# A change to a kernel

A Trainium2 kernel in raw Bass. Each change is traced through the code before it is run; then its result is given, and at the end why.

## The inputs

The reference program's inputs, by name, type and shape:

~~~text
x: float32 [128, 128, 256]
ctx_1024: float32 [128, 128, 256]
mask_1x1xSxS2_ik1: int32 [1, 1, 128, 128]
L0_attn_Wq: float32 [256, 256]
L0_attn_bq: float32 [256]
L0_attn_Wk: float32 [256, 256]
L0_attn_bk: float32 [256]
L0_attn_Wv: float32 [256, 256]
L0_attn_bv: float32 [256]
L0_attn_Wo: float32 [256, 256]
L0_attn_bo: float32 [256]
L0_xattn_wq_w: float32 [256, 256]
L0_xattn_wq_b: float32 [256]
L0_xattn_wk_w: float32 [256, 256]
L0_xattn_wk_b: float32 [256]
L0_xattn_wv_w: float32 [256, 256]
L0_xattn_wv_b: float32 [256]
L0_xattn_wo_w: float32 [256, 256]
L0_xattn_wo_b: float32 [256]
L0_ffn_W_fc: float32 [1024, 256]
L0_ffn_ln_w: float32 [1024]
L0_ffn_ln_b: float32 [1024]
L0_ffn_W_proj: float32 [256, 1024]
~~~

## The kernel

This version passes the check below. Parts that the changes do not touch are left out, as marked.

~~~python
from contextlib import ExitStack
import concourse.bass as bass
from concourse import mybir
F32, F16, BF16, I32 = mybir.dt.float32, mybir.dt.float16, mybir.dt.bfloat16, mybir.dt.int32
ALU = mybir.AluOpType
ACT = mybir.ActivationFunctionType
AX = mybir.AxisListType
P = 128
B, S, D = 128, 128, 256
H = 16
HD = D // H
F = 1024
G = 4
NG = B // G
T = G * S
KT = D // P
FT = F // P
PAIRS = H // 2
HALF = 64
# ... lines 20 to 23 left out
BLOCKS = S // VW
WS = 8.0
# ... lines 26 to 28 left out
GAMMA_EPS = 1e-6
MASKED = 1e-9
NEG = -1e30
HI, LO = 0, 1
# ... lines 33 to 39 stand in the diff
    def __init__(self, x, ctx, mask, sWq, sbq, sWk, sbk, sWv, sbv, sWo, sbo,
                 xWq, xbq, xWk, xbk, xWv, xbv, xWo, xbo, Wfc, lnw, lnb, Wp):
# ... lines 42 to 45 left out
        self.Wfc, self.lnw, self.lnb, self.Wp = Wfc, lnw, lnb, Wp
# ... lines 47 to 54 stand in the diff
        self.s2B = sb("s2B", [P, D])
        self.c2B = sb("c2B", [P, D])
        self.ident = sb("ident", [P, P])
# ... lines 58 to 69 left out
def allocators(nc, stack, program):
    sb = lambda name, shape, dt=F32: stack.enter_context(nc.sbuf_tensor(name, shape, dt))
    ps = lambda name, shape, dt=F32: stack.enter_context(nc.psum_tensor(name, shape, dt))
    sem = lambda name: program.enter_context(nc.semaphore(name))
    return sb, ps, sem
def wait(engine, sem, count):
    if not isinstance(count, int) or count > 0:
        engine.wait_ge(sem, count)
# ... lines 78 to 100 stand in the diff
            mlp.unrolled(sp, lambda i: mlp.sync(sp, i))
            mlp.await_stores(sp)
# ... lines 103 to 111 stand in the diff
        @block.scalar
        def _(act):
# ... lines 114 to 123 stand in the diff
        @block.vector
        def _(dve):
# ... lines 126 to 170 stand in the diff
        ones = sb("ones", [P, P])
# ... lines 172 to 208 stand in the diff
                act.dma_start(bcol[:, n], b.rearrange("(m p) -> p m", p=P), allow_slow_non_contiguous=True).then_inc(bias_in, 16)
            for n, b in enumerate(ins.v_biases):
# ... lines 211 to 217 stand in the diff
                nc.gpsimd.memset(t[:, :], 0.0).then_inc(zeroed, 1)
# ... lines 219 to 223 left out
            nc.gpsimd.memset(ones[:, :], 1.0).then_inc(zeroed, 1)
# ... lines 225 to 228 left out
            for r in range(2):
                if r:
                    pool.wait_ge(consts, 3)
                nc.gpsimd.affine_select(out=sh.sel[:, :, :], in_=sh.sel[:, :, :], compare_op=ALU.not_equal, fill=SHIFT,
                                        base=-(HALF * r + STEP - 1), pattern=[[-2 * STEP, FT // 2], [-STEP * FT, KT]],
                                        channel_multiplier=1).then_inc(consts, 1)
        def turn_weights(pe):
            pe.wait_ge(consts, 2)
# ... lines 237 to 243 stand in the diff
                elif n == 7:
                    pe.wait_ge(bv_split, 2)
                pe.wait_ge(w_in[n], 16)
                for mt in range(KT):
                    for kt in range(KT):
# ... lines 249 to 259 stand in the diff
            for n, w in enumerate(ORDER):
                act.wait_ge(w_T, n + 1)
                nc.scalar.activation(WT[:, w, HI], bank[:, TURN[n], :].rearrange("p (k o) -> p k o", k=KT),
                                     ACT.Copy, scale=WS).then_inc(w_hi, 1)
            act.wait_ge(w_lo, 1)
        def mask_parts(dve):
            dve.wait_ge(mask_in, 16)
# ... lines 267 to 272 left out
            for n in range(2):
                half = slice(HALF * n, HALF * (n + 1))
                nc.vector.tensor_copy(maskc2[:, n], maskc[:, half].unsqueeze(1).broadcast_to([P, 2, HALF]))
                nc.vector.tensor_copy(ident2[:, n], ident[:, half].unsqueeze(1).broadcast_to([P, 2, HALF])).then_inc(dup_done, 1)
# ... lines 277 to 280 left out
        def weights_low(dve):
# ... lines 282 to 288 stand in the diff
                    for o in range(2):
# ... lines 290 to 293 left out
                        last.then_inc(order_done, 1)
                if n == 6:
# ... lines 296 to 298 left out
                    last.then_inc(bv_split, 1)
                    dve.wait_ge(bv_split, 1)
                    for c in range(2 * KT):
                        last = nc.vector.tensor_tensor(bvB[:, LO, c], bank[:, TURN[7], c:c + 1].broadcast_to([P, P]), bvB[:, HI, c], ALU.subtract)
                    last.then_inc(bv_split, 1)
                dve.wait_ge(w_hi, n + 1)
# ... lines 305 to 312 stand in the diff
                half = slice(HALF * n, HALF * (n + 1))
                for h in range(2):
                    nc.vector.tensor_copy(pick[half, h, HALF * h:HALF * (h + 1)], ident[half, half])
            dve.wait_ge(cnt_done, 1)
            nc.vector.tensor_scalar(mfloor[:, :], cntW[:, :], 0.0, NEG, ALU.is_le, ALU.mult).then_inc(cnt_done, 1)
            for jq in range(4):
                for block in range(BLOCKS):
                    nc.vector.tensor_scalar(cntL[VW * jq:VW * (jq + 1), block:block + 1], cntW[VW * block:VW * (block + 1), :], WS, None,
# ... lines 321 to 326 stand in the diff
                for h in range(2):
# ... lines 328 to 351 stand in the diff
            nc.tensor.transpose(bank[:, 5, 0:S], maskc[:, :], ident[:, :])
            for n, (rows, cols) in enumerate(((ident2, maskc), (maskc2, ident))):
                for h in range(2):
                    at = (2 * n + h) * S
                    last = nc.tensor.matmul(bank[:, 4, at:at + S], rows[:, h].rearrange("p a c -> p (a c)"), cols[:, :], start=True, stop=True)
# ... lines 357 to 425 stand in the diff
    def __init__(self, cross, g, n):
        self.cross, self.g, self.n, self.k = cross, g, n, n // 2
        self.wq, self.wk, self.wv, self.wo = range(4 if cross else 0, 8 if cross else 4)
        self.which = 1 if cross else 0
# ... lines 430 to 432 left out
        self.src = sb(n + "_src", [P, G, D])
# ... lines 434 to 439 left out
        self.xb = sb(n + "_xb", [P, 2, G, D])
# ... lines 441 to 445 left out
        self.loaded = sem(n + "_loaded")
        self.stats_done = sem(n + "_stats_done")
        self.moments = sem(n + "_moments")
        self.var_ready = sem(n + "_var_ready")
        self.rstd_ready = sem(n + "_rstd_ready")
        self.nmean_ready = sem(n + "_nmean_ready")
        self.nmr_ready = sem(n + "_nmr_ready")
        self.xn_ready = sem(n + "_xn_ready")
        self.xb_ready = sem(n + "_xb_ready")
# ... lines 455 to 459 left out
        self.qk_lo = sem(n + "_qk_lo")
# ... lines 461 to 482 left out
def attention(nc, program, ins, sh, x1_dram, x2_dram, prep):
    x_groups = ins.x.rearrange("(n b) s d -> n s b d", b=G)
# ... lines 485 to 493 left out
    with ExitStack() as stack:
        sb, ps, sem = allocators(nc, stack, program)
# ... lines 496 to 501 stand in the diff
        odd_stk = sb("odd_stk", [P, 2, 2, FT // 2, KT, T], F16)
        even.stk, odd.stk = even_stk, odd_stk
        att = sb("att", [P, KT, T])
# ... lines 505 to 516 stand in the diff
        pbank = ps("product_bank", [P, 2, 512])
# ... lines 518 to 524 left out
        def stored_by(job):
            return stored if job.cross else x1_stored
# ... lines 527 to 532 stand in the diff
        def slots(program, first, last):
            for n in range(first, last):
                program(Slot(n))
        def stacked_by(count):
            return 16 * (STACK_DMAS * count + min(count, 2))
        def stack_rows(sp, ch, job, block):
            ring = job.k % 2
            parts, done, count = ((slice(1, 3), ch.qk_hi, 4), (slice(0, 3, 2), ch.qk_lo, 2), (slice(1, 4, 2), ch.qk_lo, 4))[block]
            sp.wait_ge(done, 4 * job.k + count)
            for j in range(FT // 2):
                rows = slice(2 * HD * j, 2 * HD * (j + 1))
                sp.dma_start(ch.stk[block::STEP, ring, :, j], qk[rows, parts]).then_inc(ch.stacked, 16)
            if block == 0:
# ... lines 546 to 552 stand in the diff
                             transpose=True).then_inc(done, 16)
# ... lines 554 to 569 left out
            def load():
                if s.load:
                    source = (x1_groups if s.load.cross else x_groups)[s.load.g]
                    if s.load.cross:
                        sp.wait_ge(x1_stored, 16 * (s.load.g + 1))
                    wait(sp, a.xb_ready, s.load.k)
                    sp.dma_start(a.src[:, :, :], source).then_inc(a.loaded, 16)
# ... lines 577 to 586 left out
            def maxima():
                if s.max:
                    sp.wait_ge(a.mT_out, s.max.k + 1)
                    sp.dma_start(a.stk[STEP - 1::2 * STEP, s.max.k % 2, 0].rearrange("p j k t -> p (j k) t"),
                                 a.negmT[:, :].unsqueeze(1).broadcast_to([H, FT, T])).then_inc(a.m_in, 16)
            turn_context()
            stacks(0)
            stacks(1)
# ... lines 595 to 603 stand in the diff
                pool.wait_ge(hi_ready, count)
                nc.gpsimd.tensor_tensor(out, src, hi, ALU.subtract).then_inc(lo_ready, 1)
# ... lines 606 to 611 left out
            def low_norm():
                if s.norm:
                    low(xs[:, LO], xn[:, :, :], xs[:, HI], a.xs_hi, a.xs_lo, s.norm.k + 1)
            def residual():
# ... lines 616 to 627 stand in the diff
                    nc.gpsimd.tensor_tensor(a.xb[:, s.norm.k % 2], a.src[:, :, :], bias, ALU.add).then_inc(a.xb_ready, 1)
            def deviations():
                if s.mom:
                    pool.wait_ge(b.moments, s.mom.k + 1)
                    nc.gpsimd.tensor_tensor(b.ve[:, :], b.mv[:, :, 1], sh.eps[:, :], ALU.add).then_inc(b.var_ready, 1)
                    nc.gpsimd.tensor_tensor(b.nmean[:, :], b.mv[:, :, 0], sh.mone[:, :].broadcast_to([P, G]), ALU.mult).then_inc(b.nmean_ready, 1)
                    pool.wait_ge(b.var_ready, s.mom.k + 1)
                    wait(pool, b.xn_ready, s.mom.k)
                    nc.gpsimd.tensor_tensor(b.rstd[:, :], b.ve[:, :], sh.mhalf[:, :], ALU.pow).then_inc(b.rstd_ready, 1)
                    pool.wait_ge(b.nmean_ready, s.mom.k + 1)
                    pool.wait_ge(b.rstd_ready, s.mom.k + 1)
                    nc.gpsimd.tensor_tensor(b.nmr[:, :], b.nmean[:, :], b.rstd[:, :], ALU.mult).then_inc(b.nmr_ready, 1)
            low_context()
# ... lines 641 to 647 stand in the diff
            act = nc.scalar
# ... lines 649 to 652 left out
            def tile(n):
                if s.proj:
# ... lines 655 to 657 left out
                    act.activation(qk[:, 1 + n // 2, n % 2], pbank[:, n % 2], ACT.Identity,
                                   bias=sh.bcol[:, 2 * s.proj.which + n // 2, n % 2:n % 2 + 1]).then_inc(b.qk_hi, 1)
# ... lines 660 to 736 left out
            values_out(1)
# ... lines 738 to 746 stand in the diff
                    g, eight = divmod(m, 2)
                    dve.tensor_reduce(a.mx[:, g * H:(g + 1) * H].rearrange("p (r e j) -> p r e j", r=2, e=2)[:, :, eight],
                                      sbank[:, :, :].rearrange("p r (j k) -> p r j k", j=4), AX.X, ALU.max).then_inc(a.max_done, 1)
            def tile(n):
                if s.proj:
                    dve.wait_ge(b.qk_hi, 4 * s.proj.k + n + 1)
# ... lines 753 to 767 left out
            def outputs(ch, job, qd):
# ... lines 769 to 789 left out
                kt, side = divmod(qd, 2)
                to = att[:, kt].rearrange("p (b t c) -> p b t c", b=G, t=BLOCKS)[:, :, :, HD * side:HD * (side + 1)]
# ... lines 792 to 796 left out
            def negate():
                if s.max:
                    dve.wait_ge(a.max_done, 8 * s.max.k + 8)
                    if s.max.cross:
                        dve.scalar_tensor_tensor(a.negm[:, :], a.mx[:, :], sh.mfloor[:, :], sh.mshift[:, :].broadcast_to([P, G * H]), ALU.max, ALU.mult).then_inc(a.negm_ready, 1)
                    else:
                        dve.tensor_tensor(a.negm[:, :], a.mx[:, :], sh.mshift[:, :].broadcast_to([P, G * H]), ALU.mult).then_inc(a.negm_ready, 1)
            def masked_arguments():
# ... lines 805 to 822 stand in the diff
            else:
                masked_values()
                outputs(a, s.out, 3)
# ... lines 826 to 851 stand in the diff
                for h in range(2):
# ... lines 853 to 906 left out
            def tile(n):
                if s.proj is None:
                    return
                k = s.proj.k
# ... lines 911 to 917 stand in the diff
                    elif s.max:
                        pe.wait_ge(a.qk_lo, 4 * s.max.k + 4)
                else:
                    pe.wait_ge(b.qk_lo, 4 * k + n - 1)
                if n == 2 and s.proj.cross:
                    pe.wait_ge(c_turned, 16 * (s.proj.g + 1))
# ... lines 924 to 991 left out
            tile(3)
# ... lines 993 to 998 stand in the diff
            products(0, 1)
# ... lines 1000 to 1013 left out
            masked_values()
# ... lines 1015 to 1020 stand in the diff
            sp.wait_ge(primed, count)
        def prime_queries(dve, ch, ring, consts):
            dve.wait_ge(consts, 4)
            dve.tensor_copy(ch.stk[:, ring, 1], sh.sel[:, :, :].unsqueeze(3).broadcast_to([P, FT // 2, KT, T])).then_inc(primed, 1)
        def prime_values(dve, ch):
# ... lines 1026 to 1037 stand in the diff
    STEPS = 2 * G
    TURN_BANK = (0, 1, 2, 0, 1, 2, 0, 1)
    with ExitStack() as stack:
        sb, ps, sem = allocators(nc, stack, program)
        src = sb("ffn_src", [P, 2, G, D])
# ... lines 1043 to 1056 left out
        hnmr = sb("hnmr", [P, G])
# ... lines 1058 to 1068 stand in the diff
        xhi_ready, xlo_ready, x_turned = sem("ffn_xhi_ready"), sem("ffn_xlo_ready"), sem("ffn_x_turned")
# ... lines 1070 to 1163 left out
        def dve_body(i):
# ... lines 1165 to 1172 left out
            for half in range(2):
                k = 2 * i + half
                n, q, f = k + 1, k - 1, k - 2
                for s in range(STEPS):
# ... lines 1177 to 1206 left out
                    if s > 3 and here(n + 1):
                        if s == 4:
                            dve.wait_ge(loaded[half], 16 * ((n + 1) // 2 + 1) if isinstance(n, int) else 16 * (i + 2))
                        dve.bn_stats(stats[:, s - 4], src[:, half, s - 4]).then_inc(stats_done, 1)
        def pe_body(i):
            pe = nc.tensor
            def second(q, t):
                pe.wait_ge(glo_ready, 8 * q + t + 1)
                for b in range(G):
# ... lines 1216 to 1222 stand in the diff
            for half in range(2):
                k = 2 * i + half
                n, q, f = k + 1, k - 1, k - 2
                for s in range(STEPS):
                    if here(q):
                        if s == 0:
                            pe.wait_ge(hid_ready, 8 * (q + 1))
                        wait(pe, glo_ready, 8 * q + s - (2 if s > 2 else (5 if s == 2 else 1)))
# ... lines 1231 to 1233 left out
                    if s == 0 and here(f):
                        second(f, FT - 1)
# ... lines 1236 to 1246 stand in the diff
                        for t in ((), (), (0,), (1,), (2,), (3,), (4,), (5, 6))[s]:
                            second(q, t)
        def load_first(sp):
# ... lines 1250 to 1255 stand in the diff
            for i in range(1, NG // 2 + 1):
# ... lines 1257 to 1260 left out
        part = Program()
        part.steps, part.unrolled, part.load_first, part.await_stores = steps, unrolled, load_first, await_stores
        part.sync, part.gpsimd, part.scalar, part.vector, part.tensor = sp_body, pool_body, act_body, dve_body, pe_body
# ... lines 1264 to 1282 left out
~~~

## The check

Each version is built for the chip and then run in the instruction-level simulator with its race detector on. The run must end, and the outputs must be finite and agree with the reference within bounds. A version can fail by a data race, a semaphore race, a deadlock, NaN or inf, wrong values, a read of memory that it has not written, or a refusal by the build. The simulator fills memory that was never written with NaN and refuses most reads of bytes that still belong to an earlier tile.

## Change 1, to the kernel above

~~~diff
--- before.py
+++ after.py
@@ -33,7 +33,8 @@
 SPLITS = ((HI, HI), (LO, HI), (HI, LO))
 SQ, SK, SV, SO, XQ, XK, XV, XO = range(8)
 STACK_DMAS = 3 * FT // 2 + 1
-PREPARED = 29600
+PREPARED = 33775
+PREPARED_LATE = 528
 LEAD = 6
 CTX_RINGS = 3
 class Inputs:
@@ -47,8 +48,6 @@
 class Shared:
     def __init__(self, sb):
         self.WT = sb("WT", [P, 8, 2, KT, D], F16)
-        self.wfcT = sb("wfcT", [P, KT, F], F16)
-        self.wpT = sb("wpT", [P, FT, D], F16)
         self.bcol = sb("bcol", [P, 4, KT])
         self.boB = sb("boB", [P, 2, D])
         self.lnwc = sb("lnwc", [P, FT])
@@ -78,23 +77,32 @@
 def decoder_layer_kernel(nc, ins, out):
     x1_dram = nc.dram_tensor("x1_scratch", (B, S, D), F32, kind="Internal").ap()
     x2_dram = nc.dram_tensor("x2_scratch", (B, S, D), F32, kind="Internal").ap()
+    wfc_dram = nc.dram_tensor("wfc_scratch", (P, KT * F), F16, kind="Internal").ap()
+    wp_dram = nc.dram_tensor("wp_scratch", (P, FT * D), F16, kind="Internal").ap()
     with ExitStack() as stack, nc.Block() as block:
         sb, _, _ = allocators(nc, stack, stack)
         sh = Shared(sb)
-        prep = setup(nc, stack, ins, sh)
+        prep = setup(nc, stack, ins, sh, wfc_dram, wp_dram)
         att = attention(nc, stack, ins, sh, x1_dram, x2_dram, prep)
-        mlp = ffn(nc, stack, sh, x2_dram, out, att)
+        mlp = ffn(nc, stack, sh, x2_dram, out, att, wfc_dram, wp_dram)
         LAST = 2 * NG
         @block.sync
         def _(sp):
             att.load_first(sp)
-            prep.load_weights(sp)
-            att.slots(lambda s: att.sync(sp, s), -3, -1)
+            prep.load_weights(sp, 0, 2)
+            att.slots(lambda s: att.sync(sp, s), -3, -2)
+            prep.load_weights(sp, 2, 8)
+            att.slots(lambda s: att.sync(sp, s, loads=False), -2, -1)
+            prep.load_ffn(sp)
             att.await_primed(sp, 1)
-            att.slots(lambda s: att.sync(sp, s), -1, 0)
+            att.slots(lambda s: att.sync(sp, s, loads=False), -1, 0)
+            att.load_second(sp)
             att.await_primed(sp, 8)
+            att.slots(lambda s: att.sync(sp, s, prep.turn_made), 0, 1)
+            att.slots(lambda s: att.sync(sp, s), 1, 2)
+            prep.store_made(sp)
             att.load_context(sp)
-            att.slots(lambda s: att.sync(sp, s), 0, LAST)
+            att.slots(lambda s: att.sync(sp, s), 2, LAST)
             mlp.load_first(sp)
             mlp.sync(sp, -1)
             att.slots(lambda s: att.sync(sp, s), LAST, LAST + 2)
@@ -103,9 +111,8 @@
         @block.gpsimd
         def _(pool):
             prep.constants(pool)
-            att.slots(lambda s: att.gpsimd(pool, s), -3, -2)
-            att.slots(lambda s: att.gpsimd(pool, s, prep.bo_done), -2, -1)
-            att.slots(lambda s: att.gpsimd(pool, s), -1, LAST)
+            att.slots(lambda s: att.gpsimd(pool, s, prep.bo_done), -3, 0)
+            att.slots(lambda s: att.gpsimd(pool, s), 0, LAST)
             mlp.gpsimd(-1)
             att.slots(lambda s: att.gpsimd(pool, s), LAST, LAST + 2)
             mlp.steps(pool, mlp.gpsimd)
@@ -114,10 +121,11 @@
             prep.load_small(act)
             att.slots(att.scalar, -3, -1)
             prep.weights_high(act)
+            att.slots(att.scalar, -1, 0)
             prep.magnitudes(act)
-            att.slots(att.scalar, -1, 0)
+            att.slots(att.scalar, 0, 1)
             prep.projection_out(act)
-            att.slots(att.scalar, 0, LAST)
+            att.slots(att.scalar, 1, LAST)
             mlp.scalar(-1)
             att.slots(att.scalar, LAST, LAST + 2)
             mlp.steps(act, mlp.scalar)
@@ -126,45 +134,45 @@
             att.prime_queries(dve, att.even, 0, prep.consts)
             att.slots(att.vector, -3, -2)
             prep.mask_parts(dve)
+            att.prime_queries(dve, att.odd, 0, prep.consts)
             att.slots(att.vector, -2, -1)
             prep.weights_low(dve)
-            prep.ternary(dve)
-            att.slots(att.vector, -1, 0)
+            att.slots(lambda s: att.vector(s, late=True), -1, 0)
+            prep.bias_out(dve)
+            prep.mask_out(dve)
+            att.prime_values(dve, att.even)
+            att.prime_queries(dve, att.even, 1, prep.consts)
+            att.prime_values(dve, att.odd)
+            att.prime_queries(dve, att.odd, 1, prep.consts)
+            att.slots(lambda s: att.vector(s, prep.ternary, first=True), 0, 1)
+            att.slots(lambda s: att.vector(s, prep.tables_out), 1, 2)
             prep.mask_tables(dve)
-            prep.tables(dve)
-            prep.ternary_out(dve)
-            prep.tables_out(dve)
-            att.prime_values(dve, att.even)
-            att.prime_queries(dve, att.odd, 0, prep.consts)
-            att.prime_queries(dve, att.even, 1, prep.consts)
-            att.prime_queries(dve, att.odd, 1, prep.consts)
-            att.prime_values(dve, att.odd)
-            att.slots(att.vector, 0, LAST)
+            att.slots(att.vector, 2, LAST)
             mlp.vector(-1)
             att.slots(att.vector, LAST, LAST + 2)
             mlp.steps(dve, mlp.vector)
         @block.tensor
         def _(pe):
             prep.turn_weights(pe)
+            att.slots(att.tensor, -3, 0)
+            prep.bias_products(pe)
+            prep.mask_products(pe)
             prep.total(pe)
-            att.slots(att.tensor, -3, 0)
-            prep.mask_products(pe)
-            prep.turn_ternary(pe, att.even.qk_lo)
-            prep.table_products(pe)
-            prep.await_tables(pe)
-            att.slots(att.tensor, 0, LAST + 2)
+            att.slots(att.tensor, 0, 1)
+            prep.await_masks(pe)
+            att.slots(lambda s: att.tensor(s, prep.table_products), 1, 2)
+            att.slots(att.tensor, 2, LAST + 2)
             mlp.steps(pe, mlp.tensor)
 class Program:
     pass
-def setup(nc, program, ins, sh):
-    WT, wfcT, wpT, bcol, boB, c2B, s2B = sh.WT, sh.wfcT, sh.wpT, sh.bcol, sh.boB, sh.c2B, sh.s2B
+def setup(nc, program, ins, sh, wfc_dram, wp_dram):
+    WT, bcol, boB, c2B, s2B = sh.WT, sh.bcol, sh.boB, sh.c2B, sh.s2B
     ident, ident16, pick, mhalf = sh.ident, sh.ident16, sh.pick, sh.mhalf
     maskB, maskBT, maskcT, cntL, mfloor = sh.maskB, sh.maskBT, sh.maskcT, sh.cntL, sh.mfloor
     with ExitStack() as stack:
         sb, ps, sem = allocators(nc, stack, program)
         held = sb("held_for_attention", [P, PREPARED])
         fnat = sb("fnat", [P, 2, F * KT])
-        neg = sb("neg", [P, F * KT])
         lnb_col = sb("lnb_col", [P, FT])
         bv_col = sb("bv_col", [P, 2 * KT])
         bvB = sb("bvB", [P, 2, 2 * KT, P], F16)
@@ -172,37 +180,53 @@
         asum = sb("asum", [P, 2])
         thr = sb("thr", [P, 2])
         nthr = sb("nthr", [P, 2])
-        cntW = sb("cntW", [P, 1])
         imask = sb("imask", [P, S], I32)
         maskc = sb("maskc", [P, S])
         maskc2 = sb("maskc2", [P, 2, 2, HALF])
         ident2 = sb("ident2", [P, 2, 2, HALF])
+        identO = sb("identO", [P, P])
+        held_late = sb("held_for_outputs", [P, PREPARED_LATE])
         wnat = sb("wnat", [P, 8, KT, D])
-        wout = sb("wout", [P, 2, KT, D])
-        wpT32 = wnat[:, 0:4].rearrange("p w k d -> p (w k) d")
+        wpT = sb("wpT_made", [P, FT, D], F16)
+        neg = sb("neg", [P, F * KT])
+        cntW = sb("cntW", [P, 1])
+        tern = wnat[:, 0:4].rearrange("p w k d -> p (w k d)").bitcast(F16).rearrange("p (n e) -> p n e", n=2)
         lnB = wnat[:, 4:6].rearrange("p w k (a c) -> p (w k a) c", c=P)
-        identO = sb("identO", [P, P])
+        wfcT = wnat[:, 6:8].rearrange("p w k d -> p (w k d)").bitcast(F16)
+        wout = neg[:, 0:2 * KT * D].rearrange("p (n k d) -> p n k d", n=2, k=KT)
+        wpT32 = neg[:, :].rearrange("p (t d) -> p t d", t=FT)
         bank = ps("setup_bank", [P, 8, 512])
         w_in = [sem("w_in%d" % n) for n in range(8)]
-        f_in, bias_in, lnb_in, lnw_in, mask_in = sem("f_in"), sem("bias_in"), sem("lnb_in"), sem("lnw_in"), sem("mask_in")
+        f_in, bias_in, mask_in = sem("f_in"), sem("bias_in"), sem("mask_in")
         zeroed, consts = sem("zeroed"), sem("consts")
         w_T, w_hi, w_lo = sem("w_T"), sem("w_hi"), sem("w_lo")
-        abs_done, total_done, gamma_done, thr_done = sem("abs_done"), sem("total_done"), sem("gamma_done"), sem("thr_done")
+        abs_done, total_done, thr_done = sem("abs_done"), sem("total_done"), sem("thr_done")
         neg_done, tern_done = sem("neg_done"), sem("tern_done")
-        fc_T, fc_out, pj_T, pj_out = sem("fc_T"), sem("fc_out"), sem("pj_T"), sem("pj_out")
+        made_turned, pj_out = sem("made_turned"), sem("pj_out")
         lnb_done, c2_mm, c2_done = sem("lnb_done"), sem("c2_mm"), sem("c2_done")
         dup_done, m_mm, m_out = sem("dup_done"), sem("m_mm"), sem("m_out")
         m_done, cnt_done = sem("m_done"), sem("cnt_done")
-        bv_turned, order_done, bv_split, bo_mm, bo_done = sem("bv_turned"), sem("order_done"), sem("bv_split"), sem("bo_mm"), sem("bo_done")
+        made_stored, bv_turned, order_done, bv_split, bo_mm, bo_done = sem("made_stored"), sem("bv_turned"), sem("order_done"), sem("bv_split"), sem("bo_mm"), sem("bo_done")
         ORDER = (SQ, SK, SV, XQ, XK, XV, SO, XO)
         TURN = (6, 7, 0, 1, 2, 3, 4, 5)
-        PROJECTION = (6, 0)
-        def load_weights(sp):
-            for n, w in enumerate(ORDER):
+        def load_weights(sp, first, last):
+            for n in range(first, last):
+                w = ORDER[n]
                 sp.dma_start(wnat[:, w], ins.weights[w].rearrange("(m p) i -> p m i", p=P)).then_inc(w_in[n], 16)
+        def load_ffn(sp):
             sp.dma_start(fnat[:, 0], ins.Wfc.rearrange("(t p) d -> p t d", p=P)).then_inc(f_in, 16)
             sp.dma_start(fnat[:, 1], ins.Wp.rearrange("(t p) h -> p t h", p=P)).then_inc(f_in, 16)
-            sp.dma_start(lnb_col[:, :], ins.lnb.rearrange("(t p) -> p t", p=P), allow_slow_non_contiguous=True).then_inc(lnb_in, 16)
+            sp.dma_start(lnb_col[:, :], ins.lnb.rearrange("(t p) -> p t", p=P), allow_slow_non_contiguous=True).then_inc(f_in, 16)
+        def turn_made(sp):
+            sp.wait_ge(tern_done, 1)
+            sp.dma_start(wfcT.rearrange("p (a s) -> p a s", s=P), tern[:, 0], transpose=True).then_inc(made_turned, 16)
+            sp.wait_ge(tern_done, 2)
+            sp.dma_start(wpT[:, :, :].rearrange("p t (m s) -> p (t m) s", s=P), tern[:, 1], transpose=True).then_inc(made_turned, 16)
+        def store_made(sp):
+            sp.wait_ge(made_turned, 32)
+            sp.dma_start(wfc_dram, wfcT).then_inc(made_stored, 16)
+            sp.dma_start(wp_dram, wpT[:, :, :].rearrange("p t d -> p (t d)")).then_inc(made_stored, 16)
+            sp.wait_ge(made_stored, 32)
         def load_small(act):
             act.dma_start(imask[:, :], ins.mask[0, 0]).then_inc(mask_in, 16)
             for n, b in enumerate(ins.qk_biases):
@@ -211,7 +235,7 @@
                 act.dma_start(bv_col[:, n * KT:(n + 1) * KT], b.rearrange("(m p) -> p m", p=P), allow_slow_non_contiguous=True).then_inc(bias_in, 16)
             for n in range(2):
                 act.dma_start(boB[:, n], ins.o_biases[n].partition_broadcast(P)).then_inc(bias_in, 16)
-            act.dma_start(sh.lnwc[:, :], ins.lnw.rearrange("(t p) -> p t", p=P), allow_slow_non_contiguous=True).then_inc(lnw_in, 16)
+            act.dma_start(sh.lnwc[:, :], ins.lnw.rearrange("(t p) -> p t", p=P), allow_slow_non_contiguous=True).then_inc(bias_in, 16)
         def constants(pool):
             nc.gpsimd.memset(sh.sel[:, :, :], 0.0).then_inc(zeroed, 1)
             for t in (ident, ident16):
@@ -237,7 +261,7 @@
             for n, w in enumerate(ORDER):
                 if n == 4:
                     pe.wait_ge(order_done, 1)
-                    pe.wait_ge(bias_in, 16 * 8)
+                    pe.wait_ge(bias_in, 16 * 9)
                     nc.tensor.matmul(bank[:, TURN[7], 0:2 * KT], identO[:, :], bv_col[:, :], start=True, stop=True).then_inc(bv_turned, 1)
                 elif n == 6:
                     pe.wait_ge(order_done, 3)
@@ -249,11 +273,12 @@
                         features = wout[:, n - 6, mt, kt * P:(kt + 1) * P] if n > 5 else wnat[:, w, mt, kt * P:(kt + 1) * P]
                         last = nc.tensor.transpose(bank[:, TURN[n], kt * D + mt * P:kt * D + (mt + 1) * P], features, ident[:, :])
                 last.then_inc(w_T, 1)
+        def bias_products(pe):
             pe.wait_ge(w_lo, 8)
             for n, wo in enumerate((SO, XO)):
                 for m, (a, wp) in enumerate(SPLITS):
                     for kt in range(KT):
-                        last = nc.tensor.matmul(bank[:, 0, n * D:(n + 1) * D], bvB[:, a, n * KT + kt], WT[:, wo, wp, kt],
+                        last = nc.tensor.matmul(bank[:, 3, n * D:(n + 1) * D], bvB[:, a, n * KT + kt], WT[:, wo, wp, kt],
                                                 start=(m == 0 and kt == 0), stop=(m == 2 and kt == KT - 1))
             last.then_inc(bo_mm, 1)
         def weights_high(act):
@@ -282,7 +307,7 @@
             for side in range(2):
                 last = nc.vector.tensor_copy(by_quads(identO[:, :], side), by_heads(ident[:, :], side))
             last.then_inc(order_done, 1)
-            dve.wait_ge(bias_in, 16 * 8)
+            dve.wait_ge(bias_in, 16 * 9)
             nc.vector.tensor_scalar(bcol[:, :, :], bcol[:, :, :], WS, None, ALU.mult)
             for n, w in enumerate(ORDER):
                 if n == 4:
@@ -305,8 +330,9 @@
                 nc.vector.scalar_tensor_tensor(WT[:, w, LO].rearrange("p k o -> p (k o)"), bank[:, TURN[n], :], WS,
                                                WT[:, w, HI].rearrange("p k o -> p (k o)"),
                                                ALU.mult, ALU.subtract).then_inc(w_lo, 1)
+        def bias_out(dve):
             dve.wait_ge(bo_mm, 1)
-            nc.vector.scalar_tensor_tensor(boB[:, :, :].rearrange("p n d -> p (n d)"), bank[:, 0, :], 1.0 / WS,
+            nc.vector.scalar_tensor_tensor(boB[:, :, :].rearrange("p n d -> p (n d)"), bank[:, 3, :], 1.0 / WS,
                                            boB[:, :, :].rearrange("p n d -> p (n d)"), ALU.mult, ALU.add).then_inc(bo_done, 1)
         def mask_tables(dve):
             for n in range(2):
@@ -321,6 +347,7 @@
                                             ALU.mult).then_inc(cnt_done, 1)
             dve.wait_ge(cnt_done, 2)
             nc.vector.tensor_scalar(mfloor[:, :], mfloor[:, :], MASKED * HD ** 0.5 * SHIFT, None, ALU.add).then_inc(cnt_done, 1)
+        def mask_out(dve):
             dve.wait_ge(m_mm, 1)
             nc.vector.tensor_copy(maskcT[:, :], bank[:, 5, 0:S])
             for n, to in enumerate((maskB, maskBT)):
@@ -328,24 +355,30 @@
                     at = (2 * n + h) * S
                     last = nc.vector.tensor_scalar(to[:, h], bank[:, 4, at:at + S], NEG, None, ALU.mult)
             last.then_inc(m_out, 1)
-        def ternary(dve):
-            dve.wait_ge(total_done, 1)
-            nc.vector.tensor_scalar(thr[:, :], bank[:, 0, 0:2], 1.0 / (F * D), GAMMA_EPS, ALU.mult, ALU.add).then_inc(gamma_done, 1)
-            dve.wait_ge(gamma_done, 1)
-            nc.vector.tensor_scalar(nthr[:, :], thr[:, :], -0.5, None, ALU.mult).then_inc(thr_done, 1)
-            dve.wait_ge(thr_done, 1)
-            nc.vector.tensor_scalar(thr[:, :], thr[:, :], 0.5, None, ALU.mult).then_inc(thr_done, 1)
-            dve.wait_ge(thr_done, 2)
-            for n in range(2):
+        def ternary(dve, m):
+            by_t, by_k = "p (t k c) -> p k t c", "p (k t c) -> p k t c"
+            if m == 1:
+                dve.wait_ge(total_done, 1)
+                nc.vector.tensor_scalar(thr[:, :], bank[:, 2, 0:2], 1.0 / (F * D), GAMMA_EPS, ALU.mult, ALU.add).then_inc(thr_done, 1)
+                dve.wait_ge(thr_done, 1)
+                nc.vector.tensor_scalar(nthr[:, :], thr[:, :], -0.5, None, ALU.mult).then_inc(thr_done, 1)
+                dve.wait_ge(thr_done, 2)
+                nc.vector.tensor_scalar(thr[:, :], thr[:, :], 0.5, None, ALU.mult).then_inc(thr_done, 1)
+                dve.wait_ge(thr_done, 3)
+            if m in (1, 3):
+                n = m // 2
                 wait(dve, tern_done, n)
                 nc.vector.tensor_scalar(neg[:, :], fnat[:, n], nthr[:, n:n + 1], None, ALU.is_lt).then_inc(neg_done, 1)
+            if m in (2, 4):
+                n = m // 2 - 1
+                natural, turned = ((by_t, by_k), (by_k, by_t))[n]
+                to, src, low = tern[:, n].rearrange(turned, k=KT, t=FT), fnat[:, n].rearrange(natural, k=KT, t=FT), neg[:, :].rearrange(natural, k=KT, t=FT)
                 dve.wait_ge(neg_done, n + 1)
-                nc.vector.scalar_tensor_tensor(fnat[:, n], fnat[:, n], thr[:, n:n + 1], neg[:, :],
-                                               ALU.is_gt, ALU.subtract).then_inc(tern_done, 1)
-        def ternary_out(dve):
-            for kt in range(KT):
-                dve.wait_ge(fc_T, kt + 1)
-                nc.vector.tensor_copy(wfcT[:, kt].rearrange("p (a h) -> p a h", a=2), bank[:, 2 * kt:2 * kt + 2, :]).then_inc(fc_out, 1)
+                for k in range(KT):
+                    last = nc.vector.scalar_tensor_tensor(to[:, k], src[:, k], thr[:, n:n + 1], low[:, k], ALU.is_gt, ALU.subtract)
+                last.then_inc(tern_done, 1)
+            if m == 6:
+                tables(dve)
         def mask_products(pe):
             pe.wait_ge(w_lo, 8)
             pe.wait_ge(dup_done, 2)
@@ -357,69 +390,47 @@
             last.then_inc(m_mm, 1)
         def total(pe):
             pe.wait_ge(abs_done, 2)
-            pe.wait_ge(bo_done, 1)
-            nc.tensor.matmul(bank[:, 0, 0:2], ones[:, :], asum[:, :], start=True, stop=True).then_inc(total_done, 1)
-        def turn_ternary(pe, tiles_out):
-            fc = fnat[:, 0].rearrange("p (t d) -> p t d", t=FT)
-            pj = fnat[:, 1].rearrange("p (t h) -> p t h", t=KT)
-            pe.wait_ge(tern_done, 2)
-            for kt in range(KT):
-                for t in range(FT):
-                    last = nc.tensor.transpose(bank[:, 2 * kt + t // 4, (t % 4) * P:(t % 4 + 1) * P],
-                                               fc[:, t, kt * P:(kt + 1) * P], ident[:, :])
-                last.then_inc(fc_T, 1)
-            for half in range(2):
-                if half:
-                    pe.wait_ge(fc_out, 1)
-                else:
-                    pe.wait_ge(tiles_out, 4)
-                for t in range(4 * half, 4 * half + 4):
-                    for m in range(KT):
-                        o = (t % 2) * D + m * P
-                        last = nc.tensor.transpose(bank[:, PROJECTION[half] + t // 2 % 2, o:o + P], pj[:, m, t * P:(t + 1) * P], ident[:, :])
-                last.then_inc(pj_T, 1)
+            nc.tensor.matmul(bank[:, 2, 0:2], ones[:, :], asum[:, :], start=True, stop=True).then_inc(total_done, 1)
         def magnitudes(act):
-            act.wait_ge(f_in, 32)
+            act.wait_ge(f_in, 48)
             for n in range(2):
                 wait(act, abs_done, n)
                 nc.scalar.activation(neg[:, :], fnat[:, n], ACT.Abs, accum_out=asum[:, n:n + 1]).then_inc(abs_done, 1)
         def projection_out(act):
-            for to in (wpT32, wpT):
-                for half in range(2):
-                    act.wait_ge(pj_T, half + 1)
-                    nc.scalar.activation(to[:, 4 * half:4 * half + 4, :].rearrange("p (a t) d -> p a (t d)", a=2),
-                                         bank[:, PROJECTION[half]:PROJECTION[half] + 2, :], ACT.Copy).then_inc(pj_out, 1)
+            act.wait_ge(made_turned, 32)
+            act.wait_ge(tern_done, 2)
+            nc.scalar.activation(wpT32[:, :, :], wpT[:, :, :], ACT.Copy).then_inc(pj_out, 1)
         def tables(dve):
-            dve.wait_ge(lnb_in, 16)
-            dve.wait_ge(lnw_in, 16)
+            dve.wait_ge(f_in, 48)
+            dve.wait_ge(bias_in, 16 * 9)
             for t in range(FT):
                 nc.vector.tensor_copy(lnB[:, t, 0:HALF], lnb_col[:, t:t + 1].broadcast_to([P, HALF]))
                 last = nc.vector.tensor_copy(lnB[:, t, HALF:P], sh.lnwc[:, t:t + 1].broadcast_to([P, HALF]))
             last.then_inc(lnb_done, 1)
-        def tables_out(dve):
+        def tables_out(dve, m):
+            if m != 2:
+                return
             dve.wait_ge(c2_mm, 1)
             for n, to in enumerate((c2B, s2B)):
                 for half in range(2):
-                    last = nc.vector.tensor_copy(to[HALF * half:HALF * (half + 1), :], bank[HALF * n:HALF * (n + 1), 2, 0:D])
+                    last = nc.vector.tensor_copy(to[HALF * half:HALF * (half + 1), :], bank[HALF * n:HALF * (n + 1), 5, 0:D])
             last.then_inc(c2_done, 1)
+            dve.wait_ge(c2_done, 1)
         def table_products(pe):
             pe.wait_ge(lnb_done, 1)
-            pe.wait_ge(fc_out, 2)
+            pe.wait_ge(pj_out, 1)
             for t in range(FT):
-                if t % 4 == 0:
-                    pe.wait_ge(pj_out, t // 4 + 1)
-                last = nc.tensor.matmul(bank[:, 2, 0:D], lnB[:, t], wpT32[:, t], start=(t == 0), stop=(t == FT - 1))
+                last = nc.tensor.matmul(bank[:, 5, 0:D], lnB[:, t], wpT32[:, t], start=(t == 0), stop=(t == FT - 1))
             last.then_inc(c2_mm, 1)
-        def await_tables(pe):
+        def await_masks(pe):
             pe.wait_ge(m_out, 1)
-            pe.wait_ge(pj_out, 4)
-            pe.wait_ge(c2_done, 1)
         prep = Program()
-        prep.load_weights, prep.load_small, prep.constants = load_weights, load_small, constants
+        prep.load_weights, prep.load_ffn, prep.load_small, prep.constants = load_weights, load_ffn, load_small, constants
+        prep.turn_made, prep.store_made = turn_made, store_made
         prep.turn_weights, prep.weights_high, prep.weights_low, prep.mask_parts = turn_weights, weights_high, weights_low, mask_parts
-        prep.mask_products, prep.turn_ternary, prep.ternary, prep.ternary_out = mask_products, turn_ternary, ternary, ternary_out
+        prep.bias_products, prep.bias_out, prep.mask_products, prep.mask_out = bias_products, bias_out, mask_products, mask_out
         prep.magnitudes, prep.projection_out, prep.mask_tables, prep.total = magnitudes, projection_out, mask_tables, total
-        prep.table_products, prep.tables, prep.tables_out, prep.await_tables = table_products, tables, tables_out, await_tables
+        prep.ternary, prep.table_products, prep.tables_out, prep.await_masks = ternary, table_products, tables_out, await_masks
         prep.consts, prep.w_lo, prep.bo_done = consts, w_lo, bo_done
         return prep
 class Job:
@@ -496,6 +507,7 @@
         even_stk = sb("even_stk", [P, 2, 2, FT // 2, KT, T], F16)
         even = Chain("even", sb, sem)
         odd = Chain("odd", sb, sem)
+        held = sb("held_wait", [P, 1])
         xn = sb("xn", [P, G, D])
         xs = sb("xs", [P, 2, G, D], F16)
         qk = sb("qk", [P, 4, KT, T], F16)
@@ -505,12 +517,11 @@
         attT = sb("attT", [P, KT, T])
         ahl = sb("ahl", [P, 2, KT, T], F16)
         prob = sb("prob", [P, 3, 2, T])
-        cin = sb("ctx_in", [P, G, D])
-        chl = sb("ctx_hl", [P, CTX_RINGS, 2, G, KT, S], F16)
         rec = sb("rec", [P, QUADS, G * BLOCKS])
         ew = sb("ew", [P, BLOCKS, G, QUADS])
         ue = sb("ue", [P, BLOCKS, G, QUADS, HD + 1])
-        held = sb("held_wait", [P, 1])
+        cin = sb("ctx_in", [P, G, D])
+        chl = sb("ctx_hl", [P, CTX_RINGS, 2, G, KT, S], F16)
         sbank = ps("score_bank", [P, 2, 512])
         ebank = ps("exp_bank", [P, 2, 512])
         obank = ps("out_bank", [P, 2, 512])
@@ -527,6 +538,7 @@
         class Slot:
             def __init__(self, n):
                 job = lambda i: jobs[i] if 0 <= i < len(jobs) else None
+                self.n = n
                 self.a, self.b = (odd, even) if n % 2 else (even, odd)
                 self.past, self.out, self.exp, self.max = job(n - 3), job(n - 2), job(n - 1), job(n)
                 self.proj, self.norm, self.mom, self.load = job(n + 1), job(n + 2), job(n + 3), job(n + 4)
@@ -546,7 +558,7 @@
                 blank = ch.stk[2 * STEP - 1::2 * STEP, ring, 1, 0, 0:1].broadcast_to([H, FT, T])
                 for first in (STEP - 1, 2 * STEP - 1)[:2 if job.k < 2 else 1]:
                     sp.dma_start(ch.stk[first::2 * STEP, ring, 0].rearrange("p j k t -> p (j k) t"), blank).then_inc(ch.stacked, 16)
-        def sp_slot(sp, s):
+        def sp_slot(sp, s, extra=None, loads=True):
             a, b = s.a, s.b
             def turn(to, done):
                 sp.dma_start(to.rearrange("p a b k s -> p (a b k) s"), xs[:, :, :, :].rearrange("p a b d -> p (a b d)"),
@@ -595,9 +607,12 @@
             load_next_context()
             turn_input()
             stacks(2)
+            if extra:
+                extra(sp)
             maxima()
             store()
-            load()
+            if loads:
+                load()
         def pool_slot(pool, s, bias_done=None):
             a, b = s.a, s.b
             def low(out, src, hi, hi_ready, lo_ready, count):
@@ -616,12 +631,15 @@
                 if s.out:
                     pool.wait_ge(a.op_out, s.out.k + 1)
                     nc.gpsimd.tensor_tensor(xn[:, :, :], xn[:, :, :], a.xb[:, s.out.k % 2], ALU.add).then_inc(a.y_ready, 1)
+            def biased_first():
+                pool.wait_ge(bias_done, 1)
+                for ch in (b, a):
+                    bias = sh.boB[:, 0:1, :].broadcast_to([P, G, D])
+                    nc.gpsimd.tensor_tensor(ch.xb[:, 0], ch.src[:, :, :], bias, ALU.add).then_inc(ch.xb_ready, 1)
             def biased():
                 if s.norm:
                     if s.out:
                         pool.wait_ge(a.y_ready, s.out.k + 1)
-                    if bias_done is not None:
-                        pool.wait_ge(bias_done, 1)
                     if s.max:
                         pool.wait_ge(a.negm_ready, s.max.k + 1)
                     bias = sh.boB[:, s.norm.which:s.norm.which + 1, :].broadcast_to([P, G, D])
@@ -641,7 +659,10 @@
             low_outputs(a, s.out, 1)
             low_norm()
             residual()
-            biased()
+            if bias_done is None:
+                biased()
+            elif s.proj:
+                biased_first()
             low_outputs(b, s.exp, 0)
             deviations()
         def act_slot(s):
@@ -738,9 +759,10 @@
             maxima_in()
             split_outputs(b, s.exp, 0)
             masked_weights()
-        def dve_slot(s):
+        def dve_slot(s, between=None, late=False, first=False):
             dve = nc.vector
             a, b = s.a, s.b
+            before = Slot(s.n - 1)
             def maximum(m):
                 if s.max:
                     dve.wait_ge(a.s_mm, 8 * s.max.k + m + 1)
@@ -805,18 +827,21 @@
                 if s.max and s.max.cross:
                     dve.wait_ge(m_turned, s.max.g + 1)
                     dve.tensor_scalar(ew[:, :, :, :].rearrange("p t b q -> p (t b q)"), sbank[:, 1, 0:BLOCKS * G * QUADS], 0.0, MASKED * HD ** 0.5, ALU.min, ALU.add).then_inc(earg_ready, 1)
-            def moments():
-                if s.mom:
-                    dve.wait_ge(b.loaded, 16 * (s.mom.k + 1))
+            def moments(b, job):
+                if job:
+                    dve.wait_ge(b.loaded, 16 * (job.k + 1))
                     for g in range(G):
                         dve.bn_stats(b.stats[:, g], b.src[:, g]).then_inc(b.stats_done, 1)
-                    dve.wait_ge(b.stats_done, 4 * s.mom.k + 4)
+                    dve.wait_ge(b.stats_done, 4 * job.k + 4)
                     dve.memset(held[:, :], 0.0)
-                    wait(dve, b.var_ready, s.mom.k)
-                    wait(dve, b.nmean_ready, s.mom.k)
+                    wait(dve, b.var_ready, job.k)
+                    wait(dve, b.nmean_ready, job.k)
                     for g in range(G):
                         last = dve.bn_aggr(b.mv[:, g], b.stats[:, g])
                     last.then_inc(b.moments, 1)
+            def more(m):
+                if between:
+                    between(dve, m)
             if s.out and s.out.cross and s.exp and s.exp.cross:
                 outputs(a, s.out, 3)
                 masked_values()
@@ -826,26 +851,34 @@
             tile(0)
             turn_att(a, s.out, 1)
             maximum(0)
+            if first:
+                moments(a, before.mom)
             tile(1)
             maximum(1)
+            more(1)
             maximum(2)
+            more(2)
             tile(2)
             tile(3)
             maximum(3)
+            more(3)
             outputs(b, s.exp, 0)
             maximum(4)
+            more(4)
             maximum(5)
             outputs(b, s.exp, 1)
             turn_att(b, s.exp, 0)
             maximum(6)
+            more(6)
             outputs(b, s.exp, 2)
             maximum(7)
             negate()
-            moments()
+            if not late:
+                moments(b, s.mom)
             masked_arguments()
         def den_jobs(job):
             return sum(1 for other in crosses if other.n < job.n and other.n % 2 == job.n % 2)
-        def pe_slot(s):
+        def pe_slot(s, extra=None):
             pe = nc.tensor
             a, b = s.a, s.b
             def add_mask(bank, mask):
@@ -911,7 +944,7 @@
                 if n == 0:
                     pe.wait_ge(b.x_turned, 16 * (k + 1))
                     if s.proj.n == 0:
-                        pe.wait_ge(prep.w_lo, 8)
+                        pe.wait_ge(prep.w_lo, 2)
                 if n < 2:
                     if s.exp:
                         pe.wait_ge(b.v_ready, 2 * s.exp.k + n + 1)
@@ -993,6 +1026,8 @@
             shifted(1)
             scores(2)
             shifted(2)
+            if extra:
+                extra(pe)
             weighted(0)
             scores(3)
             shifted(3)
@@ -1015,6 +1050,10 @@
             weighted(3)
         def load_first(sp):
             sp.dma_start(even.src[:, :, :], x_groups[0]).then_inc(even.loaded, 16)
+        def load_second(sp):
+            for ch, g in ((even, 2), (odd, 3)):
+                sp.wait_ge(ch.xb_ready, 1)
+                sp.dma_start(ch.src[:, :, :], x_groups[g]).then_inc(ch.loaded, 16)
         def load_context(sp):
             sp.dma_start(cin[:, :, :], ctx_groups[0]).then_inc(c_loaded, 16)
         def await_primed(sp, count):
@@ -1026,12 +1065,12 @@
             dve.memset(ch.vals[:, G * H * VC:], 0.0).then_inc(primed, 1)
             dve.memset(ch.vals[:, 0:G * H * VC].rearrange("p (a c) -> p a c", c=VC)[:, :, HD:VC], WS).then_inc(primed, 1)
         part = Program()
-        part.slots, part.load_first, part.load_context, part.await_primed = slots, load_first, load_context, await_primed
+        part.load_second, part.slots, part.load_first, part.load_context, part.await_primed = load_second, slots, load_first, load_context, await_primed
         part.prime_queries, part.prime_values, part.even, part.odd = prime_queries, prime_values, even, odd
         part.sync, part.gpsimd, part.scalar, part.vector, part.tensor = sp_slot, pool_slot, act_slot, dve_slot, pe_slot
         part.stored = stored
         return part
-def ffn(nc, program, sh, x2_dram, out, before):
+def ffn(nc, program, sh, x2_dram, out, before, wfc_dram, wp_dram):
     x2_groups = x2_dram.rearrange("(n b) s d -> n s b d", b=G)
     out_groups = out.rearrange("(n b) s d -> n s b d", b=G)
     HF = F // 2
@@ -1058,11 +1097,14 @@
         ghl = sb("ghl", [P, 2, FT, T], F16)
         y = sb("ffn_y", [P, 2, G, D])
         held = sb("ffn_held_wait", [P, 2, G + 1])
+        wfcT = sb("wfcT", [P, KT, F], F16)
+        wpT = sb("wpT", [P, FT, D], F16)
         hbk = ps("hbk", [P, 2, HF])
         tbk = ps("tbk", [P, 3, T])
         ybk = ps("ybk", [P, G, D])
         loaded = [sem("ffn_even_loaded"), sem("ffn_odd_loaded")]
         stored = [sem("ffn_even_stored"), sem("ffn_odd_stored")]
+        made_loaded = sem("made_loaded")
         stats_done = sem("ffn_stats_done")
         moments, var_ready, rstd_ready = sem("ffn_moments"), sem("ffn_var_ready"), sem("ffn_rstd_ready")
         nmr_ready, xn_ready, xc_ready = sem("ffn_nmr_ready"), sem("ffn_xn_ready"), sem("ffn_xc_ready")
@@ -1216,7 +1258,7 @@
                     if t == 0 and b % 2 == 0:
                         wait(pe, y_ready, 4 * (q - 1) + b + 2)
                     for part in (HI, LO):
-                        last = pe.matmul(ybk[:, b], ghl[:, part, t, b * S:(b + 1) * S], sh.wpT[:, t],
+                        last = pe.matmul(ybk[:, b], ghl[:, part, t, b * S:(b + 1) * S], wpT[:, t],
                                          start=(t == 0 and part == HI and b % 2 == 0), stop=(t == FT - 1 and part == LO),
                                          skip_group_check=True)
                 last.then_inc(y_mm, 1)
@@ -1236,11 +1278,13 @@
                     if here(k):
                         if s == 0:
                             pe.wait_ge(x_turned, 16 * (k + 1))
+                            if isinstance(k, int) and k == 0:
+                                pe.wait_ge(made_loaded, 32)
                         wait(pe, hid_ready, 8 * k + s - 1)
                         for part in (HI, LO):
                             for kt in range(KT):
                                 last = pe.matmul(hbk[:, s % 2], xhl[:, half, part, s // 2, kt],
-                                                 sh.wfcT[:, kt, s % 2 * HF:(s % 2 + 1) * HF],
+                                                 wfcT[:, kt, s % 2 * HF:(s % 2 + 1) * HF],
                                                  start=(part == HI and kt == 0), stop=(part == LO and kt == KT - 1))
                         last.then_inc(h_mm, 1)
                     if here(q):
@@ -1250,6 +1294,8 @@
             sp.wait_ge(before.stored, 16 * (NG - 2))
             for n in range(2):
                 sp.dma_start(src[:, n], x2_groups[n]).then_inc(loaded[n], 16)
+            sp.dma_start(wfcT[:, :, :].rearrange("p k f -> p (k f)"), wfc_dram).then_inc(made_loaded, 16)
+            sp.dma_start(wpT[:, :, :].rearrange("p t d -> p (t d)"), wp_dram).then_inc(made_loaded, 16)
         def unrolled(sp, body):
             body(0)
             sp.wait_ge(before.stored, 16 * NG)
~~~

### Trace

1. The diff, in order.
- Constants: PREPARED 33775, PREPARED_LATE 528. `wfcT`/`wpT` leave Shared for DRAM scratches.
- Queue programs of all five engines are reordered: SP loads, `late`/`first`/`between`/`extra` hooks, priming.
- Setup: `wout` and `wpT32` now alias `neg`; `tern`, `lnB`, `wfcT` alias `wnat`; `wpT_made` is new; `held_late` is new. Several semaphores merge (`f_in` 48, `bias_in` 144).
- Banks: bias product to bank 3, total to bank 2, tables to bank 5. `w_lo` wait falls from 8 to 2.
- Ternary weights are turned by DMA, stored, and reloaded by ffn under `made_loaded`.
- Attention: `biased_first`, delayed `moments`, `load_second`, cin/chl moved last.

2. Aliases, shapes. `wnat[:, 0:4]` is 4*2*256 = 2048 fp32 = 4096 F16, so `tern` is 2 x 2048. `wnat[:, 6:8]` is 1024 fp32 = 2048 F16 = KT*F. `lnB` is 1024 fp32 = 8*128. `wout` takes 1024 of neg's 2048; `wpT32` takes all 2048. All fit.

3. Does the turned layout match? For n=0, fnat is (t k c) and tern is written (k t c). Block a = k*8+t turned gives out[c, k, t, p] = Wfc[t*128+p, k*128+c], which is wfcT. For n=1, fnat is (k t c) and tern (t k c); block t*2+k gives wpT[c, t, k*128+p]. Both are right. The operands are 2-byte, go to SBUF, and are issued on SP, as the Trainium skill's DMA transpose constraints ask. They share SP's stream with the printed activation transposes, so no second stream is visible.

4. Lifetime of `neg`. wout's last readers are the transposes n=6,7; `weights_high` waits `w_T` 8 on the same queue before `magnitudes` writes neg. `total` waits abs_done 2, ternary m=1 waits total_done, m=2 waits neg_done 1, m=3 waits tern_done 1, m=4 waits neg_done 2. `projection_out` waits tern_done 2 before writing wpT32. Ordered throughout. `thr_done` reaches 1, 2, 3 in a chain with matching waits.

5. Lifetime of `tern` and `wfcT`. The first DVE write comes after w_hi 8 was waited in `weights_low`, so all transposes of wnat are over. `turn_made` waits tern_done 1 and 2; `store_made` waits made_turned 32 and then made_stored 32, before `load_context` writes cin. ffn's `load_first` is later on SP. PE waits made_loaded 32 at k=0, before both wfcT and the later wpT.

6. Can SP and DVE block each other in slot 0? SP holds at tern_done 2, given after DVE `maximum(4)`. DVE needs qk_hi of job 1 and s_mm of job 0, whose stacks precede `turn_made` on SP; `maxima` and `load` after it serve later work. `projection_out` follows scalar slot 0. No cycle shows.

7. `moments`. DVE slot -1 is late, so job(2) is handled in slot 0: `before` is Slot(-1), mom = job(2), and a of slot 0 is even; the parity agrees. Pool slot -1 waits b.moments for job 2 and stays there until DVE slot 0 passes `maximum(0)`. DVE reaches it through tile(0), fed by x_turned of job 1, whose `low_norm` is earlier in pool slot -1. Where scalar slot 0 normalises job 2 relative to tile(0) is left out; the printed lines show no cycle.

8. `load_second`. `biased_first` runs in slot -1, the only one of -3..-1 with a proj; it gives one xb_ready to each chain after bo_done. bo_done needs `bias_products` after PE slot -1 and DVE slot -1, neither of which needs the rest of pool slot -1. SP then loads groups 2 and 3; the skipped loads were jobs 2 and 3. Counts become 2 per chain, which `moments` with job.k = 1 awaits as 32.

9. `w_lo` 2: tiles 0 and 1 need only SQ. pbank is presumably banks 6 and 7, used by TURN[0] and TURN[1], which are read out by w_lo 1 and 2. Tile 2 waits b.qk_lo 1, which DVE gives after all of `weights_low`, so eight parts exist for SV and the rest.

10. Bank 5 in slot 1. `table_products` runs before `weighted(0)`; `tables_out` runs at m=2 after `maximum(2)`, and DVE then holds on c2_done. Later scores wait on maxima issued after that, so a later weighted product in bank 5, if one stands behind those scores, is held behind the copy. Bank 5's mask copy is closed by `await_masks` before slot 1. Total in bank 2 is read in slot 0 before any exp job exists.

11. Masks. `mask_out` precedes DVE slot 0, while PE waits m_out only after slot 0. Does PE slot 0 read maskB or maskBT? `add_mask`'s callers are left out. Also `mask_tables`, which writes `pick`, cntL and mfloor, now follows DVE slot 1; mfloor serves cross jobs only, many slots later, but the readers of `pick` are left out. This is the largest open risk: a self-attention reader in slot 0 or 1 could be a data race or give wrong values. No printed reader is met.

12. Memory. cin + chl = 4096 + 12288 = 16384 B, just wnat's size, preceded by `held_late`. cntW lies after neg, beyond those. The attention total cannot be formed from the printed lines; the sizes look fitted to the new order. Tensors before cin that overlie fnat, such as prob, are first written in slot 1, after scalar waited tern_done 2.

13. Weighing. The riskiest new printed access is the bank 5 product inside slot 1, closed by `dve.wait_ge(c2_done, 1)` ahead of later maxima; the riskiest unseen one is `pick` or the masks. No certain fault follows from the printed lines, so the forecast is a pass, with a data race the leading alternative.

Verdict before the run: it passes the check (chance of passing: 63 in 100).

### Result

The version passed the check. It also gave the right result on a Trainium2 chip.

## Why change 1 passed

A near version failed with a data race:

~~~text
RaceCondition: Single-core race (core 0)
WRITE(out_bank) without proper synchronization with prior op READ(setup_bank) which is DVE instruction #129, but this WRITE is only synchronized with DVE instructions through #127.
Prior Instruction I-7880 : DVE TensorCopy out=[dt.float32@c2B_set+16384:[[256, 64], [1, 256]]] in=[dt.float32@setup_bank_set+2560:[[4096, 64], [1, 256]]] 
Current Instruction I-7890 : DVE StreamTranspose wait:S[even_pv_done]>=1 out=[dt.float32@out_bank_set+512:[[1024, 128], [1, 512]]] in=[dt.float32@out_bank_set:[[1024, 128], [1, 512]]]  update:S[even_o_turned]++1
~~~

From that version to this one:

~~~diff
--- before.py
+++ after.py
@@ -181,5 +181,4 @@
         thr = sb("thr", [P, 2])
         nthr = sb("nthr", [P, 2])
-        cntW = sb("cntW", [P, 1])
         imask = sb("imask", [P, S], I32)
         maskc = sb("maskc", [P, S])
@@ -191,4 +190,5 @@
         wpT = sb("wpT_made", [P, FT, D], F16)
         neg = sb("neg", [P, F * KT])
+        cntW = sb("cntW", [P, 1])
         tern = wnat[:, 0:4].rearrange("p w k d -> p (w k d)").bitcast(F16).rearrange("p (n e) -> p n e", n=2)
         lnB = wnat[:, 4:6].rearrange("p w k (a c) -> p (w k a) c", c=P)
@@ -416,4 +416,5 @@
                     last = nc.vector.tensor_copy(to[HALF * half:HALF * (half + 1), :], bank[HALF * n:HALF * (n + 1), 5, 0:D])
             last.then_inc(c2_done, 1)
+            dve.wait_ge(c2_done, 1)
         def table_products(pe):
             pe.wait_ge(lnb_done, 1)
~~~

The place most easily broken is PSUM bank 5 in slot 1. There `more(2)` runs `tables_out`, whose copies read `bank[HALF * n:HALF * (n + 1), 5, 0:D]`, and `outputs(b, s.exp, 0)` follows on the same engine, after `more(3)`. `score_bank` and `exp_bank` take two banks each and come first, which puts `out_bank` on banks 4 and 5. The near version's message agrees: it reports a clash between `out_bank` at offset 512 and `setup_bank` at offset 2560 (5 x 512), so the two are the same bank.

The near version's message names the pair. DVE TensorCopy I-7880 reads `setup_bank` at 2560. DVE StreamTranspose I-7890 writes `out_bank` at 512, and is ordered with DVE only through #127, while the read is #129. Its wait, `even_pv_done` >= 1, says nothing about the copies.

Of the two differences, the one that bears on this pair is the added `dve.wait_ge(c2_done, 1)`. The other moves `cntW`, an SBUF tensor that neither named instruction touches. `c2_done` is raised by the last of the four copies, so nothing DVE issues afterwards can overwrite bank 5 before they end. The deciding rule comes from the message: queue position on DVE alone does not order a read with a later write. The Trainium skill's VectorE page says the DRAIN does not make a same-engine read-after-write safe; it gives no case for this write-after-read. The near version on a chip: not run.

The trace in hindsight. The forecast was right. Steps 10 and 13 decided it: both rest on bank 5 and on `dve.wait_ge(c2_done, 1)`. The writer they guard against is "a later weighted product in bank 5", a PE write argued through left-out lines; the one the near run shows is DVE's own StreamTranspose, which the trace did not consider. Steps 7, 9, 11 and 12 also rested on left-out lines or a guess ("presumably banks 6 and 7"). For the simulator, the pass settles the doubts on the masks, on `pick`, and on the space total. The chip gave the right result.

To carry over. When setup work that reads a PSUM bank is moved in among steps that reuse the bank, look for the next writer on the same engine too, and check that a wait or an explicit drain orders it after the last read.
